# Median-threshold search rewritten with a counted bracket, first-layer stages split and reordered, exact fallback armed on the device-side flag count

A Trainium2 kernel in Tile, reviewed for correctness before it was run.

## The reference

~~~python
import numpy as np
import jax
import jax.numpy as jnp
def _softmax(x, axis=-1):
    return jax.nn.softmax(x, axis=axis)
def _gelu(x):
    return jax.nn.gelu(x, approximate=True)
def _silu(x):
    return jax.nn.silu(x)
def _sigmoid(x):
    return jax.nn.sigmoid(x)
def _layernorm(x, axis=-1, eps=1e-05):
    m = jnp.mean(x, axis=axis, keepdims=True)
    v = jnp.var(x, axis=axis, keepdims=True)
    return (x - m) / jnp.sqrt(v + eps)
def _scatter_add(tgt, idx, src, axis=0):
    return tgt.at[idx].add(src)
def _segment_sum(src, seg, n):
    return jax.ops.segment_sum(src, seg, n)
kernel_name = 'mk_sandwich_d1_jaxref_r8_d6efd1'
def setup_inputs(seed: int=0):
    np.random.seed(seed)
    _w = jnp.asarray
    def _L0_attn_setup():
        import jax, jax.numpy as jnp
        import numpy as np
        K_FACTOR = 0.5
        key = jax.random.key(seed)
        k1, k2, k3, k4 = jax.random.split(key, 4)
        B, S, H, I = (1, 256, 512, 1376)
        x = jax.random.normal(k1, (B, S, H), dtype=jnp.float32)
        w_gate = jax.random.normal(k2, (I, H), dtype=jnp.float32) * 0.02
        w_up = jax.random.normal(k3, (I, H), dtype=jnp.float32) * 0.02
        w_down = jax.random.normal(k4, (H, I), dtype=jnp.float32) * 0.02
        return {'x': x, 'w_gate': w_gate, 'w_up': w_up, 'w_down': w_down}
    _L0_attn_in = _L0_attn_setup()
    def _L0_ffn_setup():
        import jax, jax.numpy as jnp
        import numpy as np
        D = 512
        F = 1376
        B, S = (4, 256)
        key = jax.random.key(seed)
        k_x, k_g, k_u, k_d = jax.random.split(key, 4)
        scale = 0.02
        return {'x': jax.random.normal(k_x, (B, S, D), dtype=jnp.float32), 'W_gate': jax.random.normal(k_g, (F, D), dtype=jnp.float32) * scale, 'W_up': jax.random.normal(k_u, (F, D), dtype=jnp.float32) * scale, 'W_down': jax.random.normal(k_d, (D, F), dtype=jnp.float32) * scale}
    _L0_ffn_in = _L0_ffn_setup()
    _d = {'L0_attn_x': _L0_attn_in['x'], 'L0_attn_w_gate': _L0_attn_in['w_gate'], 'L0_attn_w_up': _L0_attn_in['w_up'], 'L0_attn_w_down': _L0_attn_in['w_down'], 'L0_ffn_W_gate': _L0_ffn_in['W_gate'], 'L0_ffn_W_up': _L0_ffn_in['W_up'], 'L0_ffn_W_down': _L0_ffn_in['W_down']}
    _x0 = _d['L0_attn_x']
    _d['L0_attn_x'] = jax.random.normal(jax.random.fold_in(jax.random.key(seed), 1), (4, 512, 512), dtype=_x0.dtype)
    del _x0
    return _d
def reference(L0_attn_x, L0_attn_w_gate, L0_attn_w_up, L0_attn_w_down, L0_ffn_W_gate, L0_ffn_W_up, L0_ffn_W_down):
    def _L0_attn_ref(x, w_gate, w_up, w_down):
        import jax, jax.numpy as jnp
        import numpy as np
        K_FACTOR = 0.5
        s = jax.nn.silu(jnp.einsum('bsh,ih->bsi', x, w_gate))
        B, S, I = s.shape
        k = int(K_FACTOR * I)
        _, idx = jax.lax.top_k(-jnp.abs(s), k)
        flat = s.reshape(B * S, I)
        rows = jnp.arange(B * S)[:, None]
        flat = flat.at[rows, idx.reshape(B * S, k)].set(0.0)
        s = flat.reshape(B, S, I)
        s = s * jnp.einsum('bsh,ih->bsi', x, w_up)
        return jnp.einsum('bsi,hi->bsh', s, w_down)
    def _L0_ffn_ref(x, W_gate, W_up, W_down):
        import jax, jax.numpy as jnp
        import numpy as np
        D = 512
        F = 1376
        B, S = (4, 256)
        out_shape = x.shape[:-1] + (W_down.shape[0],)
        xt = x.reshape(-1, x.shape[-1])
        up = xt @ W_up.T
        gate = jax.nn.silu(xt @ W_gate.T)
        y = gate * up @ W_down.T
        return y.reshape(out_shape)
    x = L0_attn_x
    x = x + _layernorm(_L0_attn_ref(_layernorm(x, axis=-1), L0_attn_w_gate, L0_attn_w_up, L0_attn_w_down), axis=-1)
    x = x + _layernorm(_L0_ffn_ref(_layernorm(x, axis=-1), L0_ffn_W_gate, L0_ffn_W_up, L0_ffn_W_down), axis=-1)
    return x
_drawn_inputs = setup_inputs
def setup_inputs(seed=0):
    import zlib
    import numpy as np
    out = dict(_drawn_inputs(seed))
    spreads = {}
    factors = {}
    for name, (base, spread) in spreads.items():
        noise = np.random.default_rng([zlib.crc32(name.encode()), seed]).standard_normal(out[name].shape)
        drawn = base * np.exp(spread * noise) if base else spread * noise
        out[name] = jnp.asarray(drawn.astype(out[name].dtype))
    for name, factor in factors.items():
        out[name] = (out[name] * factor).astype(out[name].dtype)
    return out
~~~

## The kernel before

This version passed the check below.

~~~python
from contextlib import ExitStack
import concourse.bass as bass
import concourse.tile as tile
from concourse import mybir
from concourse.bass import ts
from concourse.masks import make_identity
from concourse._compat import with_exitstack
F32 = mybir.dt.float32
BF16 = mybir.dt.bfloat16
I32 = mybir.dt.int32
AF = mybir.ActivationFunctionType
ALU = mybir.AluOpType
AX = mybir.AxisListType
P = 128
EPS = 1e-5
C0 = 0.79
DENS = 620.0
SPAN = 180.0
AIM = 4.0
STEPS = 5
@with_exitstack
def sandwich_kernel(
    ctx: ExitStack,
    tc: tile.TileContext,
    x: bass.AP,
    a_wg: bass.AP,
    a_wu: bass.AP,
    a_wd: bass.AP,
    f_wg: bass.AP,
    f_wu: bass.AP,
    f_wd: bass.AP,
    out: bass.AP,
):
    nc = tc.nc
    NT, H = x.shape
    I = a_wg.shape[1]
    K = int(0.5 * I)
    assert 2 * K == I
    NH = H // P
    NTT = NT // P
    TB = 4
    NI = (I + P - 1) // P
    isz = [min(P, I - i * P) for i in range(NI)]
    FULL = I // P
    CH = [(0, 464), (464, 456), (920, 456)]
    assert CH[-1][0] + CH[-1][1] == I
    N = TB * P
    const = ctx.enter_context(tc.tile_pool(name="const", bufs=1))
    small = ctx.enter_context(tc.tile_pool(name="small", bufs=6))
    psum = ctx.enter_context(tc.tile_pool(name="psum", bufs=2, space=bass.MemoryType.PSUM))
    ident = const.tile([P, P], F32, name="ident")
    make_identity(nc, ident)
    nhalf = const.tile([P, 1], F32, name="nhalf")
    nc.gpsimd.memset(nhalf, -0.5)
    onec = const.tile([P, 1], F32, name="onec")
    nc.gpsimd.memset(onec, 1.0)
    iota = const.tile([P, 10], F32, name="iota")
    for j in range(10):
        nc.gpsimd.memset(iota[:, j : j + 1], float(j - 1))
    flags = const.tile([P, NTT], F32, name="flags")
    xall = const.tile([P, NTT, H], F32, name="xall")
    def load_x(b):
        nc.sync.dma_start(
            xall[:, ts(b, TB), :],
            x[ts(b, TB * P), :].rearrange("(t p) h -> p t h", p=P),
        )
    def load_up(pool, wg_d, wu_d, layer):
        wg = pool.tile([P, NH, I], F32, tag="wg", name=f"wg{layer}")
        wu = pool.tile([P, NH, I], F32, tag="wu", name=f"wu{layer}")
        for c in range(NH):
            nc.sync.dma_start(wg[:, c, :], wg_d[ts(c, P), :])
        for c in range(NH):
            nc.sync.dma_start(wu[:, c, :], wu_d[ts(c, P), :])
        return wg, wu
    def load_down(pool, wd_d, layer):
        wd = pool.tile([P, NI, H], F32, tag="wd", name=f"wd{layer}")
        nc.sync.dma_start(
            wd[:, :FULL, :], wd_d[: FULL * P, :].rearrange("(c p) h -> p c h", p=P)
        )
        if FULL < NI:
            nc.sync.dma_start(wd[: isz[-1], FULL, :], wd_d[FULL * P :, :])
        return wd
    def layernorm(dst, src, nm):
        st = small.tile([P, 6], F32, tag="st", name=f"st_{nm}")
        nc.vector.bn_stats(st, src)
        mv = small.tile([P, 2], F32, tag="mv", name=f"mv_{nm}")
        nc.vector.bn_aggr(mv, st)
        ve = small.tile([P, 1], F32, tag="ve", name=f"ve_{nm}")
        nc.vector.tensor_scalar(ve, mv[:, 1:2], EPS, None, ALU.add)
        rs = small.tile([P, 1], F32, tag="rs", name=f"rs_{nm}")
        nc.gpsimd.tensor_tensor(rs, ve, nhalf, ALU.pow)
        nc.vector.tensor_scalar(dst, src, mv[:, 0:1], rs, ALU.subtract, ALU.mult)
    def normed_T(work, t, dst, nm):
        xn = work.tile([P, H], F32, tag="xn", name=f"xn_{nm}")
        layernorm(xn, xall[:, t, :], f"i{nm}")
        pt = psum.tile([P, 4, P], F32, tag="pt", name=f"pt_{nm}")
        for c in range(NH):
            nc.tensor.transpose(pt[:, c, :], xn[:, ts(c, P)], ident)
        nc.scalar.copy(dst, pt)
    def gate_up(work, t, wg, wu, v, p, acc, nm):
        xT = work.tile([P, NH, P], F32, tag="xT", name=f"xT_{nm}")
        normed_T(work, t, xT, f"a{nm}")
        for ci, (c0, cs) in enumerate(CH):
            pg = psum.tile([P, 512], F32, tag="pg", name=f"pg_{nm}_{ci}")
            pu = psum.tile([P, 512], F32, tag="pu", name=f"pu_{nm}_{ci}")
            for ps, w in ((pg, wg), (pu, wu)):
                for c in range(NH):
                    nc.tensor.matmul(
                        ps[:, :cs],
                        xT[:, c, :],
                        w[:, c, c0 : c0 + cs],
                        start=(c == 0),
                        stop=(c == NH - 1),
                    )
            s = work.tile([P, 464], F32, tag="s", name=f"s_{nm}_{ci}")
            nc.scalar.activation(s[:, :cs], pg[:, :cs], AF.Silu)
            nc.scalar.activation(
                v[:, c0 : c0 + cs], s[:, :cs], AF.Abs,
                accum_out=None if acc is None else acc[:, ci : ci + 1],
            )
            nc.vector.tensor_mul(p[:, c0 : c0 + cs], s[:, :cs], pu[:, :cs])
    def down1(work, t, h, wd, nm):
        hT = work.tile([P, NI, P], F32, tag="hT", name=f"hT_{nm}", bufs=1)
        for g0 in range(0, NI, 4):
            n = min(4, NI - g0)
            pt = psum.tile([P, 4, P], F32, tag="pt", name=f"ph_{nm}_{g0}")
            for k in range(n):
                i = g0 + k
                nc.tensor.transpose(
                    pt[: isz[i], k, :], h[:, i * P : i * P + isz[i]], ident
                )
            nf = n if g0 + n <= FULL else n - 1
            nc.scalar.copy(hT[:, g0 : g0 + nf, :], pt[:, :nf, :])
            if nf < n:
                nc.scalar.copy(hT[: isz[-1], NI - 1, :], pt[: isz[-1], nf, :])
        py = psum.tile([P, H], F32, tag="py", name=f"py_{nm}")
        for i in range(NI):
            nc.tensor.matmul(
                py,
                hT[: isz[i], i, :],
                wd[: isz[i], i, :],
                start=(i == 0),
                stop=(i == NI - 1),
            )
        z = work.tile([P, H], F32, tag="z", name=f"z_{nm}")
        layernorm(z, py, f"o{nm}")
        nc.gpsimd.tensor_add(xall[:, t, :], xall[:, t, :], z)
    def second_layer(work, big, wg, wu, wd, nm):
        def block_in(b):
            halves = [
                big.tile([P, 2, N], F32, tag="b5", name=f"xTb{nm}_{b}_{q}")
                for q in range(NH // 2)
            ]
            for k in range(TB):
                t = b * TB + k
                xn = work.tile([P, H], F32, tag="xn", name=f"xnb{nm}_{t}")
                layernorm(xn, xall[:, t, :], f"ib{nm}_{t}")
                pt = psum.tile([P, 4, P], F32, tag="pt", name=f"ptb{nm}_{t}")
                for c in range(NH):
                    nc.tensor.transpose(pt[:, c, :], xn[:, ts(c, P)], ident)
                for q, half in enumerate(halves):
                    nc.scalar.copy(half[:, :, ts(k, P)], pt[:, 2 * q : 2 * q + 2, :])
            return halves
        nxt = block_in(0)
        for b in range(NTT // TB):
            xT = nxt
            hT = []
            for i in range(NI):
                n = isz[i]
                if i % 2 == 0:
                    hT.append(big.tile([P, 2, N], F32, tag="b5", name=f"hTb{nm}_{b}_{i}"))
                pg = psum.tile([P, N], F32, tag="pg", name=f"fg{nm}_{b}_{i}")
                pu = psum.tile([P, N], F32, tag="pu", name=f"fu{nm}_{b}_{i}")
                for ps, w in ((pg, wg), (pu, wu)):
                    for c in range(NH):
                        nc.tensor.matmul(
                            ps[:n, :],
                            w[:, c, i * P : i * P + n],
                            xT[c // 2][:, c % 2, :],
                            start=(c == 0),
                            stop=(c == NH - 1),
                        )
                s = work.tile([P, N], F32, tag="sb", name=f"sb{nm}_{b}_{i}")
                nc.scalar.activation(s[:n, :], pg[:n, :], AF.Silu)
                nc.vector.tensor_mul(hT[i // 2][:n, i % 2, :], s[:n, :], pu[:n, :])
            if b + 1 < NTT // TB:
                nxt = block_in(b + 1)
            for k in range(TB):
                t = b * TB + k
                py = psum.tile([P, H], F32, tag="py", name=f"fy{nm}_{t}")
                for i in range(NI):
                    nc.tensor.matmul(
                        py,
                        hT[i // 2][: isz[i], i % 2, ts(k, P)],
                        wd[: isz[i], i, :],
                        start=(i == 0),
                        stop=(i == NI - 1),
                    )
                z = work.tile([P, H], F32, tag="z", name=f"fz{nm}_{t}")
                layernorm(z, py, f"f{nm}_{t}")
                o = work.tile([P, H], F32, tag="o", name=f"o{nm}_{t}")
                nc.gpsimd.tensor_add(o, xall[:, t, :], z)
                nc.sync.dma_start(out[ts(t, P), :], o)
    class Unit:
        def __init__(self, j, big, work, wg, wu, wd):
            self.j, self.big, self.work = j, big, work
            self.wg, self.wu, self.wd = wg, wu, wd
            self.tiles = [2 * j, 2 * j + 1]
        def prep(self):
            self.v, self.p = [], []
            acc = small.tile([P, 2, 3], F32, tag="acc", name=f"acc_{self.j}")
            for i, t in enumerate(self.tiles):
                v = self.big.tile([P, I], F32, tag="b5", name=f"v_{t}")
                p = self.big.tile([P, I], F32, tag="b5", name=f"p_{t}")
                gate_up(self.work, t, self.wg, self.wu, v, p, acc[:, i, :], f"{t}")
                self.v.append(v)
                self.p.append(p)
            self.acc = acc
        def search(self):
            j = self.j
            tot = small.tile([P, 2], F32, tag="tot", name=f"tot_{j}")
            nc.vector.tensor_reduce(tot, self.acc, AX.X, ALU.add)
            lo = small.tile([P, 2, 2], F32, tag="lo", name=f"lo_{j}")
            hi = small.tile([P, 2, 2], F32, tag="hi", name=f"hi_{j}")
            cur = small.tile([P, 2, 2], F32, tag="cur", name=f"cur_{j}")
            nc.gpsimd.memset(lo[:, 1, :], 2.0 * SPAN)
            nc.gpsimd.memset(hi[:, 1, :], -2.0 * SPAN)
            c0 = -C0 / I
            nc.vector.tensor_scalar(cur[:, 0, :], tot, c0, None, ALU.mult)
            nc.vector.tensor_scalar(
                lo[:, 0, :], tot, c0 * (1.0 - SPAN / DENS), None, ALU.mult
            )
            nc.vector.tensor_scalar(
                hi[:, 0, :], tot, c0 * (1.0 + SPAN / DENS), None, ALU.mult
            )
            for k in range(STEPS):
                nm = f"{j}_{k}"
                for i, v in enumerate(self.v):
                    junk = self.work.tile([P, I], BF16, tag="junka", name=f"ja_{nm}_{i}", bufs=1)
                    nc.scalar.activation(
                        junk, v, AF.Sign, bias=cur[:, 0, i : i + 1],
                        accum_out=cur[:, 1, i : i + 1],
                    )
                mlo = small.tile([P, 2], I32, tag="mlo", name=f"mlo_{nm}")
                mhi = small.tile([P, 2], I32, tag="mhi", name=f"mhi_{nm}")
                nc.vector.tensor_scalar(mlo, cur[:, 1, :], 0.0, None, ALU.is_gt)
                nc.vector.tensor_scalar(mhi, cur[:, 1, :], 0.0, None, ALU.is_le)
                for q in range(2):
                    nc.vector.copy_predicated(lo[:, q, :], mlo, cur[:, q, :])
                    nc.vector.copy_predicated(hi[:, q, :], mhi, cur[:, q, :])
                d = small.tile([P, 2, 2], F32, tag="d", name=f"d_{nm}")
                nc.vector.tensor_sub(d, hi, lo)
                r = small.tile([P, 2], F32, tag="r", name=f"r_{nm}")
                nc.vector.reciprocal(r, d[:, 1, :])
                nc.vector.scalar_tensor_tensor(
                    r, lo[:, 1, :], 2.0 * AIM, r, ALU.add, ALU.mult
                )
                nc.vector.tensor_mul(r, r, d[:, 0, :])
                cur = small.tile([P, 2, 2], F32, tag="cur", name=f"cur_{nm}")
                nc.vector.tensor_sub(cur[:, 0, :], lo[:, 0, :], r)
            fin = small.tile([P, 2], I32, tag="mhi", name=f"fin_{j}")
            nc.vector.tensor_scalar(fin, hi[:, 1, :], -14.5, None, ALU.is_gt)
            nc.vector.copy_predicated(cur[:, 0, :], fin, hi[:, 0, :])
            ext = small.tile([P, 2, 9], F32, tag="ext", name=f"ext_{j}")
            nc.vector.tensor_scalar(ext[:, :, 0], cur[:, 0, :], -1.0, None, ALU.mult)
            cnt = small.tile([P, 2], F32, tag="cnt", name=f"cnt_{j}")
            for i, v in enumerate(self.v):
                mk = self.work.tile([P, I], BF16, tag="mk", name=f"mk_{j}_{i}", bufs=1)
                nc.vector.tensor_scalar(
                    mk, v, ext[:, i, 0:1], None, ALU.is_lt, ALU.add,
                    accum_out=cnt[:, i : i + 1],
                )
                w = self.work.tile([P, I], F32, tag="w", name=f"w_{j}_{i}", bufs=1)
                nc.vector.tensor_mul(w, v, mk)
                nc.vector.max(ext[:, i, 1:9], w)
            e = small.tile([P, 2], F32, tag="e", name=f"e_{j}")
            nc.vector.tensor_scalar(e, cnt, float(-K), None, ALU.add)
            thr = small.tile([P, 2], F32, tag="thr", name=f"thr_{j}")
            nxt = small.tile([P, 2], F32, tag="nxt", name=f"nxt_{j}")
            for i, v in enumerate(self.v):
                pick = small.tile([P, 9], F32, tag="pick", name=f"pk_{j}_{i}")
                nc.vector.scalar_tensor_tensor(
                    pick[:, :8], iota[:, 1:9], e[:, i : i + 1], ext[:, i, :8],
                    ALU.is_equal, ALU.mult, accum_out=thr[:, i : i + 1],
                )
                pick = small.tile([P, 9], F32, tag="pick", name=f"pn_{j}_{i}")
                nc.vector.scalar_tensor_tensor(
                    pick, iota[:, 0:9], e[:, i : i + 1], ext[:, i, :],
                    ALU.is_equal, ALU.mult, accum_out=nxt[:, i : i + 1],
                )
            nc.vector.tensor_tensor(
                flags[:, 2 * j : 2 * j + 2], nxt, thr, ALU.is_ge
            )
            for i in range(2):
                p = self.p[i]
                nc.vector.scalar_tensor_tensor(
                    p, self.v[i], thr[:, i : i + 1], p, ALU.is_ge, ALU.mult
                )
        def finish(self):
            for i, t in enumerate(self.tiles):
                down1(self.work, t, self.p[i], self.wd, f"{t}")
    load_x(0)
    with ExitStack() as sctx:
        wpool = sctx.enter_context(tc.tile_pool(name="w", bufs=1))
        big = sctx.enter_context(tc.tile_pool(name="big", bufs=12))
        work = sctx.enter_context(tc.tile_pool(name="work", bufs=2))
        wg, wu = load_up(wpool, a_wg, a_wu, 0)
        wd = load_down(wpool, a_wd, 0)
        for b in range(1, NTT // TB):
            load_x(b)
        units = [Unit(j, big, work, wg, wu, wd) for j in range(NTT // 2)]
        units[0].prep()
        for j, u in enumerate(units):
            u.search()
            if j + 1 < len(units):
                units[j + 1].prep()
            if j > 0:
                units[j - 1].finish()
        units[-1].finish()
        bad = small.tile([P, 1], F32, tag="bad", name="bad")
        nc.vector.tensor_reduce(bad, flags, AX.X, ALU.add)
        pb = psum.tile([P, 512], F32, tag="pt", name="pbad")
        nc.tensor.matmul(pb[:1, :1], bad, onec, start=True, stop=True)
        badi = const.tile([1, 1], I32, name="badi")
        nc.vector.tensor_copy(badi, pb[:1, :1])
        wg, wu = load_up(wpool, f_wg, f_wu, 1)
        wd = load_down(wpool, f_wd, 1)
        second_layer(work, big, wg, wu, wd, "")
    nbad = nc.values_load(badi[0:1, 0:1], min_val=0, max_val=999999)
    with tc.If(nbad > 99999):
        general_path(
            tc, nc, x, a_wg, a_wu, a_wd, f_wg, f_wu, f_wd, load_x, load_up, load_down,
            gate_up, down1, second_layer, small, NTT, TB, I, K,
        )
def general_path(
    tc, nc, x, a_wg, a_wu, a_wd, f_wg, f_wu, f_wd, load_x, load_up, load_down,
    gate_up, down1, second_layer, small, NTT, TB, I, K,
):
    with ExitStack() as sctx:
        wpool = sctx.enter_context(tc.tile_pool(name="gw", bufs=1))
        big = sctx.enter_context(tc.tile_pool(name="gbig", bufs=12))
        work = sctx.enter_context(tc.tile_pool(name="gwork", bufs=1))
        ones = work.tile([P, I], BF16, tag="ones", name="g_ones")
        nc.gpsimd.memset(ones, 1.0)
        for b in range(NTT // TB):
            load_x(b)
        wg, wu = load_up(wpool, a_wg, a_wu, "g0")
        wd = load_down(wpool, a_wd, "g0")
        for t in range(NTT):
            v = big.tile([P, I], F32, tag="b5", name=f"gv_{t}")
            p = big.tile([P, I], F32, tag="b5", name=f"gp_{t}")
            gate_up(work, t, wg, wu, v, p, None, f"g{t}")
            T = small.tile([P, 1], I32, tag="gT", name=f"gT_{t}")
            nc.vector.memset(T, 0)
            mk = work.tile([P, I], BF16, tag="mk", name=f"gmk_{t}")
            def count(thr, nm):
                cnt = small.tile([P, 1], F32, tag="gcnt", name=f"gcnt_{nm}")
                nc.vector.tensor_scalar(
                    mk, v, thr, None, ALU.is_lt, ALU.add, accum_out=cnt
                )
                return cnt
            for bit in range(30, -1, -1):
                cand = small.tile([P, 1], I32, tag="gcand", name=f"gcand_{t}_{bit}")
                nc.vector.tensor_scalar(cand, T, 1 << bit, None, ALU.bitwise_or)
                cnt = count(cand.bitcast(F32), f"{t}_{bit}")
                ok = small.tile([P, 1], I32, tag="gok", name=f"gok_{t}_{bit}")
                nc.vector.tensor_scalar(ok, cnt, K - 0.5, None, ALU.is_lt)
                nc.vector.copy_predicated(T, ok, cand)
            thr = T.bitcast(F32)
            cnt = count(thr, f"{t}_l")
            neg = small.tile([P, 1], F32, tag="gneg", name=f"gneg_{t}")
            nc.vector.tensor_scalar(neg, cnt, float(-K), None, ALU.add)
            eq = work.tile([P, I], BF16, tag="geq", name=f"geq_{t}")
            nc.vector.tensor_scalar(eq, v, thr, None, ALU.is_equal)
            run = work.tile([P, I], F32, tag="w", name=f"grun_{t}")
            nc.vector.tensor_tensor_scan(run, ones, eq, neg, ALU.mult, ALU.add)
            nc.vector.scalar_tensor_tensor(mk, run, 0.0, eq, ALU.is_gt, ALU.mult)
            nc.vector.scalar_tensor_tensor(run, v, thr, mk, ALU.is_gt, ALU.add)
            nc.vector.tensor_mul(p, p, run)
            down1(work, t, p, wd, f"g{t}")
        wg, wu = load_up(wpool, f_wg, f_wu, "g1")
        wd = load_down(wpool, f_wd, "g1")
        second_layer(work, big, wg, wu, wd, "g")
def kernel(**inputs):
    import numpy as _np
    import concourse.bacc as _bacc
    from concourse.bass_utils import run_bass_kernel_spmd as _run
    x = _np.asarray(inputs["L0_attn_x"])
    B, S, H = x.shape
    named = [("x", x.reshape(B * S, H))]
    for name in (
        "L0_attn_w_gate",
        "L0_attn_w_up",
        "L0_attn_w_down",
        "L0_ffn_W_gate",
        "L0_ffn_W_up",
        "L0_ffn_W_down",
    ):
        named.append((name, _np.asarray(inputs[name]).T))
    nc = _bacc.Bacc("TRN2", target_bir_lowering=False, num_devices=1)
    arrays, args = {}, []
    for name, a in named:
        a = _np.ascontiguousarray(a)
        arrays[f"in_{name}_dram"] = a
        args.append(
            nc.dram_tensor(
                f"in_{name}_dram", a.shape, mybir.dt.from_np(a.dtype), kind="ExternalInput"
            ).ap()
        )
    args.append(nc.dram_tensor("out_0_dram", (B * S, H), F32, kind="ExternalOutput").ap())
    with tile.TileContext(nc) as tc:
        sandwich_kernel(tc, *args)
    r = _run(nc, [arrays], core_ids=[0])
    return r.results[0]["out_0_dram"].reshape(B, S, H)
~~~

## The change

The bracket search for each row's median |silu| now takes six ScalarE sign counts and derives the rank excess directly from the last upper bracket, so the separate VectorE counting pass goes away. The low and high bracket updates become two predicated copies over a broadcast mask, with the interpolation clamped so that it never leaves the bracket. The first layer is split into norm, products, search, turn and finish, so that a later unit's normalisation and an earlier unit's transposes can overlap the search. A second flag row reports values equal to the threshold, and any flag now sends the kernel to the exact bitwise path.

~~~diff
--- before.py
+++ after.py
@@ -16,9 +16,9 @@
 C0 = 0.79
 DENS = 620.0
 SPAN = 180.0
 AIM = 4.0
-STEPS = 5
+STEPS = 6
 @with_exitstack
 def sandwich_kernel(
     ctx: ExitStack,
     tc: tile.TileContext,
@@ -56,9 +56,9 @@
     nc.gpsimd.memset(onec, 1.0)
     iota = const.tile([P, 10], F32, name="iota")
     for j in range(10):
         nc.gpsimd.memset(iota[:, j : j + 1], float(j - 1))
-    flags = const.tile([P, NTT], F32, name="flags")
+    flags = const.tile([P, 2, NTT], F32, name="flags")
     xall = const.tile([P, NTT, H], F32, name="xall")
     def load_x(b):
         nc.sync.dma_start(
             xall[:, ts(b, TB), :],
@@ -89,18 +89,18 @@
         nc.vector.tensor_scalar(ve, mv[:, 1:2], EPS, None, ALU.add)
         rs = small.tile([P, 1], F32, tag="rs", name=f"rs_{nm}")
         nc.gpsimd.tensor_tensor(rs, ve, nhalf, ALU.pow)
         nc.vector.tensor_scalar(dst, src, mv[:, 0:1], rs, ALU.subtract, ALU.mult)
-    def normed_T(work, t, dst, nm):
+    def norm_in(work, t, nm):
+        xT = work.tile([P, NH, P], F32, tag="xT", name=f"xT_{nm}", bufs=4)
         xn = work.tile([P, H], F32, tag="xn", name=f"xn_{nm}")
         layernorm(xn, xall[:, t, :], f"i{nm}")
         pt = psum.tile([P, 4, P], F32, tag="pt", name=f"pt_{nm}")
         for c in range(NH):
             nc.tensor.transpose(pt[:, c, :], xn[:, ts(c, P)], ident)
-        nc.scalar.copy(dst, pt)
-    def gate_up(work, t, wg, wu, v, p, acc, nm):
-        xT = work.tile([P, NH, P], F32, tag="xT", name=f"xT_{nm}")
-        normed_T(work, t, xT, f"a{nm}")
+        nc.scalar.copy(xT, pt)
+        return xT
+    def gate_up(work, xT, wg, wu, v, p, acc, nm):
         for ci, (c0, cs) in enumerate(CH):
             pg = psum.tile([P, 512], F32, tag="pg", name=f"pg_{nm}_{ci}")
             pu = psum.tile([P, 512], F32, tag="pu", name=f"pu_{nm}_{ci}")
             for ps, w in ((pg, wg), (pu, wu)):
@@ -111,17 +111,17 @@
                         w[:, c, c0 : c0 + cs],
                         start=(c == 0),
                         stop=(c == NH - 1),
                     )
-            s = work.tile([P, 464], F32, tag="s", name=f"s_{nm}_{ci}")
+            s = work.tile([P, 512], F32, tag="s", name=f"s_{nm}_{ci}")
             nc.scalar.activation(s[:, :cs], pg[:, :cs], AF.Silu)
             nc.scalar.activation(
                 v[:, c0 : c0 + cs], s[:, :cs], AF.Abs,
                 accum_out=None if acc is None else acc[:, ci : ci + 1],
             )
             nc.vector.tensor_mul(p[:, c0 : c0 + cs], s[:, :cs], pu[:, :cs])
-    def down1(work, t, h, wd, nm):
-        hT = work.tile([P, NI, P], F32, tag="hT", name=f"hT_{nm}", bufs=1)
+    def turn(work, h, nm):
+        hT = work.tile([P, NI, P], F32, tag="hT", name=f"hT_{nm}", bufs=2)
         for g0 in range(0, NI, 4):
             n = min(4, NI - g0)
             pt = psum.tile([P, 4, P], F32, tag="pt", name=f"ph_{nm}_{g0}")
             for k in range(n):
@@ -132,8 +132,10 @@
             nf = n if g0 + n <= FULL else n - 1
             nc.scalar.copy(hT[:, g0 : g0 + nf, :], pt[:, :nf, :])
             if nf < n:
                 nc.scalar.copy(hT[: isz[-1], NI - 1, :], pt[: isz[-1], nf, :])
+        return hT
+    def down1(work, t, hT, wd, nm):
         py = psum.tile([P, H], F32, tag="py", name=f"py_{nm}")
         for i in range(NI):
             nc.tensor.matmul(
                 py,
@@ -179,9 +181,9 @@
                             xT[c // 2][:, c % 2, :],
                             start=(c == 0),
                             stop=(c == NH - 1),
                         )
-                s = work.tile([P, N], F32, tag="sb", name=f"sb{nm}_{b}_{i}")
+                s = work.tile([P, N], F32, tag="s", name=f"sb{nm}_{b}_{i}")
                 nc.scalar.activation(s[:n, :], pg[:n, :], AF.Silu)
                 nc.vector.tensor_mul(hT[i // 2][:n, i % 2, :], s[:n, :], pu[:n, :])
             if b + 1 < NTT // TB:
                 nxt = block_in(b + 1)
@@ -197,32 +199,33 @@
                         stop=(i == NI - 1),
                     )
                 z = work.tile([P, H], F32, tag="z", name=f"fz{nm}_{t}")
                 layernorm(z, py, f"f{nm}_{t}")
-                o = work.tile([P, H], F32, tag="o", name=f"o{nm}_{t}")
-                nc.gpsimd.tensor_add(o, xall[:, t, :], z)
-                nc.sync.dma_start(out[ts(t, P), :], o)
+                nc.gpsimd.tensor_add(z, xall[:, t, :], z)
+                nc.sync.dma_start(out[ts(t, P), :], z)
     class Unit:
         def __init__(self, j, big, work, wg, wu, wd):
             self.j, self.big, self.work = j, big, work
             self.wg, self.wu, self.wd = wg, wu, wd
             self.tiles = [2 * j, 2 * j + 1]
-        def prep(self):
+        def norm(self):
+            self.xT = [norm_in(self.work, t, f"{t}") for t in self.tiles]
+        def products(self):
             self.v, self.p = [], []
             acc = small.tile([P, 2, 3], F32, tag="acc", name=f"acc_{self.j}")
             for i, t in enumerate(self.tiles):
                 v = self.big.tile([P, I], F32, tag="b5", name=f"v_{t}")
                 p = self.big.tile([P, I], F32, tag="b5", name=f"p_{t}")
-                gate_up(self.work, t, self.wg, self.wu, v, p, acc[:, i, :], f"{t}")
+                gate_up(self.work, self.xT[i], self.wg, self.wu, v, p, acc[:, i, :], f"{t}")
                 self.v.append(v)
                 self.p.append(p)
             self.acc = acc
         def search(self):
             j = self.j
             tot = small.tile([P, 2], F32, tag="tot", name=f"tot_{j}")
             nc.vector.tensor_reduce(tot, self.acc, AX.X, ALU.add)
             lo = small.tile([P, 2, 2], F32, tag="lo", name=f"lo_{j}")
-            hi = small.tile([P, 2, 2], F32, tag="hi", name=f"hi_{j}")
+            hi = small.tile([P, 2, 2], F32, tag="cur", name=f"hi_{j}")
             cur = small.tile([P, 2, 2], F32, tag="cur", name=f"cur_{j}")
             nc.gpsimd.memset(lo[:, 1, :], 2.0 * SPAN)
             nc.gpsimd.memset(hi[:, 1, :], -2.0 * SPAN)
             c0 = -C0 / I
@@ -235,47 +238,43 @@
             )
             for k in range(STEPS):
                 nm = f"{j}_{k}"
                 for i, v in enumerate(self.v):
-                    junk = self.work.tile([P, I], BF16, tag="junka", name=f"ja_{nm}_{i}", bufs=1)
+                    junk = self.work.tile([P, I], BF16, tag="junk", name=f"ja_{nm}_{i}", bufs=1)
                     nc.scalar.activation(
                         junk, v, AF.Sign, bias=cur[:, 0, i : i + 1],
                         accum_out=cur[:, 1, i : i + 1],
                     )
-                mlo = small.tile([P, 2], I32, tag="mlo", name=f"mlo_{nm}")
-                mhi = small.tile([P, 2], I32, tag="mhi", name=f"mhi_{nm}")
-                nc.vector.tensor_scalar(mlo, cur[:, 1, :], 0.0, None, ALU.is_gt)
-                nc.vector.tensor_scalar(mhi, cur[:, 1, :], 0.0, None, ALU.is_le)
-                for q in range(2):
-                    nc.vector.copy_predicated(lo[:, q, :], mlo, cur[:, q, :])
-                    nc.vector.copy_predicated(hi[:, q, :], mhi, cur[:, q, :])
+                low = small.tile([P, 2], I32, tag="low", name=f"low_{nm}")
+                nc.vector.tensor_scalar(low, cur[:, 1, :], 0.0, None, ALU.is_gt)
+                both = low.unsqueeze(1).to_broadcast([P, 2, 2])
+                nc.vector.copy_predicated(lo, both, cur)
+                nc.vector.copy_predicated(cur, both, hi)
+                hi = cur
+                if k + 1 == STEPS:
+                    break
                 d = small.tile([P, 2, 2], F32, tag="d", name=f"d_{nm}")
                 nc.vector.tensor_sub(d, hi, lo)
                 r = small.tile([P, 2], F32, tag="r", name=f"r_{nm}")
                 nc.vector.reciprocal(r, d[:, 1, :])
                 nc.vector.scalar_tensor_tensor(
                     r, lo[:, 1, :], 2.0 * AIM, r, ALU.add, ALU.mult
                 )
-                nc.vector.tensor_mul(r, r, d[:, 0, :])
+                nc.vector.scalar_tensor_tensor(
+                    r, r, -1.0, d[:, 0, :], ALU.max, ALU.mult
+                )
                 cur = small.tile([P, 2, 2], F32, tag="cur", name=f"cur_{nm}")
                 nc.vector.tensor_sub(cur[:, 0, :], lo[:, 0, :], r)
-            fin = small.tile([P, 2], I32, tag="mhi", name=f"fin_{j}")
-            nc.vector.tensor_scalar(fin, hi[:, 1, :], -14.5, None, ALU.is_gt)
-            nc.vector.copy_predicated(cur[:, 0, :], fin, hi[:, 0, :])
-            ext = small.tile([P, 2, 9], F32, tag="ext", name=f"ext_{j}")
-            nc.vector.tensor_scalar(ext[:, :, 0], cur[:, 0, :], -1.0, None, ALU.mult)
-            cnt = small.tile([P, 2], F32, tag="cnt", name=f"cnt_{j}")
+            ext = small.tile([P, 2, 10], F32, tag="ext", name=f"ext_{j}")
+            nc.vector.tensor_scalar(ext[:, :, 0], hi[:, 0, :], -1.0, None, ALU.mult)
+            e = small.tile([P, 2], F32, tag="e", name=f"e_{j}")
+            nc.vector.tensor_scalar(e, hi[:, 1, :], -0.5, None, ALU.mult)
             for i, v in enumerate(self.v):
-                mk = self.work.tile([P, I], BF16, tag="mk", name=f"mk_{j}_{i}", bufs=1)
-                nc.vector.tensor_scalar(
-                    mk, v, ext[:, i, 0:1], None, ALU.is_lt, ALU.add,
-                    accum_out=cnt[:, i : i + 1],
-                )
                 w = self.work.tile([P, I], F32, tag="w", name=f"w_{j}_{i}", bufs=1)
-                nc.vector.tensor_mul(w, v, mk)
+                nc.vector.scalar_tensor_tensor(
+                    w, v, ext[:, i, 0:1], v, ALU.is_le, ALU.mult
+                )
                 nc.vector.max(ext[:, i, 1:9], w)
-            e = small.tile([P, 2], F32, tag="e", name=f"e_{j}")
-            nc.vector.tensor_scalar(e, cnt, float(-K), None, ALU.add)
             thr = small.tile([P, 2], F32, tag="thr", name=f"thr_{j}")
             nxt = small.tile([P, 2], F32, tag="nxt", name=f"nxt_{j}")
             for i, v in enumerate(self.v):
                 pick = small.tile([P, 9], F32, tag="pick", name=f"pk_{j}_{i}")
@@ -284,22 +283,25 @@
                     ALU.is_equal, ALU.mult, accum_out=thr[:, i : i + 1],
                 )
                 pick = small.tile([P, 9], F32, tag="pick", name=f"pn_{j}_{i}")
                 nc.vector.scalar_tensor_tensor(
-                    pick, iota[:, 0:9], e[:, i : i + 1], ext[:, i, :],
+                    pick, iota[:, 0:9], e[:, i : i + 1], ext[:, i, :9],
                     ALU.is_equal, ALU.mult, accum_out=nxt[:, i : i + 1],
                 )
-            nc.vector.tensor_tensor(
-                flags[:, 2 * j : 2 * j + 2], nxt, thr, ALU.is_ge
-            )
             for i in range(2):
                 p = self.p[i]
                 nc.vector.scalar_tensor_tensor(
                     p, self.v[i], thr[:, i : i + 1], p, ALU.is_ge, ALU.mult
                 )
+            nc.vector.tensor_tensor(flags[:, 0, 2 * j : 2 * j + 2], nxt, thr, ALU.is_ge)
+            nc.vector.tensor_tensor(
+                flags[:, 1, 2 * j : 2 * j + 2], ext[:, :, 1], ext[:, :, 0], ALU.is_ge
+            )
+        def turn(self):
+            self.hT = [turn(self.work, self.p[i], f"{t}") for i, t in enumerate(self.tiles)]
         def finish(self):
             for i, t in enumerate(self.tiles):
-                down1(self.work, t, self.p[i], self.wd, f"{t}")
+                down1(self.work, t, self.hT[i], self.wd, f"{t}")
     load_x(0)
     with ExitStack() as sctx:
         wpool = sctx.enter_context(tc.tile_pool(name="w", bufs=1))
         big = sctx.enter_context(tc.tile_pool(name="big", bufs=12))
@@ -308,34 +310,41 @@
         wd = load_down(wpool, a_wd, 0)
         for b in range(1, NTT // TB):
             load_x(b)
         units = [Unit(j, big, work, wg, wu, wd) for j in range(NTT // 2)]
-        units[0].prep()
+        n = len(units)
+        units[0].norm()
+        units[0].products()
+        units[1].norm()
         for j, u in enumerate(units):
             u.search()
-            if j + 1 < len(units):
-                units[j + 1].prep()
+            if j + 1 < n:
+                units[j + 1].products()
+            if j + 2 < n:
+                units[j + 2].norm()
             if j > 0:
+                units[j - 1].turn()
                 units[j - 1].finish()
+        units[-1].turn()
         units[-1].finish()
         bad = small.tile([P, 1], F32, tag="bad", name="bad")
-        nc.vector.tensor_reduce(bad, flags, AX.X, ALU.add)
+        nc.vector.tensor_reduce(bad, flags, AX.XY, ALU.add)
         pb = psum.tile([P, 512], F32, tag="pt", name="pbad")
         nc.tensor.matmul(pb[:1, :1], bad, onec, start=True, stop=True)
         badi = const.tile([1, 1], I32, name="badi")
         nc.vector.tensor_copy(badi, pb[:1, :1])
         wg, wu = load_up(wpool, f_wg, f_wu, 1)
         wd = load_down(wpool, f_wd, 1)
         second_layer(work, big, wg, wu, wd, "")
-    nbad = nc.values_load(badi[0:1, 0:1], min_val=0, max_val=999999)
-    with tc.If(nbad > 99999):
+    nbad = nc.values_load(badi[0:1, 0:1], min_val=0, max_val=2 * P * NTT)
+    with tc.If(nbad > 0):
         general_path(
             tc, nc, x, a_wg, a_wu, a_wd, f_wg, f_wu, f_wd, load_x, load_up, load_down,
-            gate_up, down1, second_layer, small, NTT, TB, I, K,
+            gate_up, norm_in, turn, down1, second_layer, small, NTT, TB, I, K,
         )
 def general_path(
     tc, nc, x, a_wg, a_wu, a_wd, f_wg, f_wu, f_wd, load_x, load_up, load_down,
-    gate_up, down1, second_layer, small, NTT, TB, I, K,
+    gate_up, norm_in, turn, down1, second_layer, small, NTT, TB, I, K,
 ):
     with ExitStack() as sctx:
         wpool = sctx.enter_context(tc.tile_pool(name="gw", bufs=1))
         big = sctx.enter_context(tc.tile_pool(name="gbig", bufs=12))
@@ -348,9 +357,9 @@
         wd = load_down(wpool, a_wd, "g0")
         for t in range(NTT):
             v = big.tile([P, I], F32, tag="b5", name=f"gv_{t}")
             p = big.tile([P, I], F32, tag="b5", name=f"gp_{t}")
-            gate_up(work, t, wg, wu, v, p, None, f"g{t}")
+            gate_up(work, norm_in(work, t, f"g{t}"), wg, wu, v, p, None, f"g{t}")
             T = small.tile([P, 1], I32, tag="gT", name=f"gT_{t}")
             nc.vector.memset(T, 0)
             mk = work.tile([P, I], BF16, tag="mk", name=f"gmk_{t}")
             def count(thr, nm):
@@ -376,9 +385,9 @@
             nc.vector.tensor_tensor_scan(run, ones, eq, neg, ALU.mult, ALU.add)
             nc.vector.scalar_tensor_tensor(mk, run, 0.0, eq, ALU.is_gt, ALU.mult)
             nc.vector.scalar_tensor_tensor(run, v, thr, mk, ALU.is_gt, ALU.add)
             nc.vector.tensor_mul(p, p, run)
-            down1(work, t, p, wd, f"g{t}")
+            down1(work, t, turn(work, p, f"g{t}"), wd, f"g{t}")
         wg, wu = load_up(wpool, f_wg, f_wu, "g1")
         wd = load_down(wpool, f_wd, "g1")
         second_layer(work, big, wg, wu, wd, "g")
 def kernel(**inputs):
~~~

## The check

The check is the build for the chip, then a run in the instruction-level simulator with its race detector on. The run must end, and the outputs must be finite and agree with the reference within bounds. The ways it can end:

A. it passes
B. a data race: two accesses to the same memory (SBUF, PSUM or DRAM) that nothing orders, a PSUM bank conflict among them
C. a semaphore race: a wait that different increments can meet, or an increment or clear that is not ordered with a wait and can change what the wait sees
D. deadlock or hang: instructions wait on each other for ever, whether the build finds the cycle, the simulator stops, or the run times out
E. NaN or inf turns up in an output or on the way
F. wrong values: finite, but they differ from the reference by more than the check allows
G. a read of memory that was never written or still holds another tile's data, or an access out of bounds
H. the build refuses the kernel: no space, an operand or instruction that the hardware rules do not allow, or a check of the builder such as low-precision accumulation
I. the chip stops the program with an error

## The review, before the run

**Space.** In `work`, `xT` grows by 4096 B and `hT` by 5632 B per partition. Merging `sb` into `s` and dropping `o` and `mk` save 3712, 4096 and 2752 B, a net of about −832 B. `flags` adds 64 B, and `small` loses four tags for one new one. The main scope is therefore smaller than the version that built. In the fallback, `gwork` rises to about 39 KB but stays below the main `work`, and its pools open after the main ones close. PSUM remains four tags times two banks.

**Slots, in program order.**
- `b5`, 12 slots: `products()` of unit j+1 can reuse the slots of unit j−2, whose `turn()` was emitted one trip earlier. At most ten tiles are live.
- `xT`, 4 slots: `units[j + 2].norm()` follows `units[j + 1].products()`, and the slots it needs belong to unit j, already consumed.
- `hT`, 2 slots: each `turn()` is followed by its `finish()` before the next `turn()`.
- `cur`, 6 slots: seven tiles per unit including `hi`, but only the old `hi` and the current `cur` are live together.
- `junk` and `w` have one slot each, written and drained in order.

Every tag is feasible in emission order, so no slot cycle appears.

**Ordering.** ScalarE reads `cur[:, 0, i]` as bias and writes `cur[:, 1, i]`. `low` reads the sums before `copy_predicated(cur, both, hi)` overwrites `cur`. These are tracked tile accesses. The in-place `nc.gpsimd.tensor_add(z, ...)` is followed by a DMA from `z`, which holds the slot until it lands. `norm()` reads the `xall` tiles of unit j+2 while `finish()` writes those of unit j−1, which are disjoint.

**Search algebra.** With S = #above − #below, S > 0 moves `lo`. Otherwise `cur` becomes `hi`; where `low` holds, `cur` receives the old `hi`. The pair (−t, S) therefore always stays matched. `lo[:, 1]` > 0 and `hi[:, 1]` ≤ 0 always, so the reciprocal never sees zero. The factor is −(lo+8)/(lo−hi), and the max with −1 keeps the new point in the bracket.

Once the excess is 0 to 7 it stays usable: at 4 or less the same point is probed again up to rounding, and at 5 to 7 a failed probe only moves `lo`.

**Threshold pick.** `e = -0.5*S` equals below − 688 when no value equals t. `ext[0]` is t and `ext[1:9]` holds the eight largest values ≤ t, so `thr = ext[e]` for 0..7 and `nxt = ext[e+1]`. An excess beyond 7, an unevaluated `hi` (e = 180) or a half-integer e gives 0 ≥ 0, which is flagged. An even number of ties is caught by `ext[:, :, 1] >= ext[:, :, 0]`. Column 9 of `ext` is never read.

**Flags.** All 2×16 columns are written over eight units, and `AX.XY` reduces them to one column. The largest sum is 2·128·16 = 4096, which matches `max_val`.

**Shapes and names.** `low` [P,2] becomes a [P,2,2] mask with a zero step, matching `lo` and `cur`. The method `turn` calls the enclosing function, because method bodies skip class scope. The main and `g` tile names do not collide.

**Least trusted place.** `tc.If(nbad > 0)` can now be taken, while the old limit 99999 could never be reached. About 620 counts per unit of relative change times an fp32 step near 1e-7 over 2048 rows gives roughly a tenth of a chance for each kind of tie, plus a few rows that might not converge.

Read through, the fallback is sound. It reloads `xall`, builds the K-th smallest bit pattern, and breaks ties in index order by the scan. It rewrites all of `out`. Its remaining exposure is the second write of `out` and the longer run.

A: 0.87, B: 0.02, C: 0.01, D: 0.02, E: 0.01, F: 0.03, G: 0.01, H: 0.03, I: 0.00
Forecast: A

## The result

The version passed the check. It also gave the right result on a Trainium2 chip.

## An earlier try

An earlier version of this change read memory that it had not written, or went out of bounds:

~~~text
RuntimeError: Attempt to read data for sbuf tensor flags_84 (id: 10) accessed memory that's partially uninitialized
~~~

From that version to this one:

~~~diff
--- before.py
+++ after.py
@@ -17,7 +17,7 @@
 DENS = 620.0
 SPAN = 180.0
 AIM = 4.0
-STEPS = 5
+STEPS = 6
 @with_exitstack
 def sandwich_kernel(
     ctx: ExitStack,
@@ -57,7 +57,7 @@
     iota = const.tile([P, 10], F32, name="iota")
     for j in range(10):
         nc.gpsimd.memset(iota[:, j : j + 1], float(j - 1))
-    flags = const.tile([P, NTT], F32, name="flags")
+    flags = const.tile([P, 2, NTT], F32, name="flags")
     xall = const.tile([P, NTT, H], F32, name="xall")
     def load_x(b):
         nc.sync.dma_start(
@@ -81,25 +81,25 @@
             nc.sync.dma_start(wd[: isz[-1], FULL, :], wd_d[FULL * P :, :])
         return wd
     def layernorm(dst, src, nm):
-        st = small.tile([P, 6], F32, tag="st", bufs=3, name=f"st_{nm}")
+        st = small.tile([P, 6], F32, tag="st", name=f"st_{nm}")
         nc.vector.bn_stats(st, src)
-        mv = small.tile([P, 2], F32, tag="mv", bufs=3, name=f"mv_{nm}")
+        mv = small.tile([P, 2], F32, tag="mv", name=f"mv_{nm}")
         nc.vector.bn_aggr(mv, st)
-        ve = small.tile([P, 1], F32, tag="ve", bufs=3, name=f"ve_{nm}")
+        ve = small.tile([P, 1], F32, tag="ve", name=f"ve_{nm}")
         nc.vector.tensor_scalar(ve, mv[:, 1:2], EPS, None, ALU.add)
-        rs = small.tile([P, 1], F32, tag="rs", bufs=3, name=f"rs_{nm}")
+        rs = small.tile([P, 1], F32, tag="rs", name=f"rs_{nm}")
         nc.gpsimd.tensor_tensor(rs, ve, nhalf, ALU.pow)
         nc.vector.tensor_scalar(dst, src, mv[:, 0:1], rs, ALU.subtract, ALU.mult)
-    def normed_T(work, t, dst, nm):
+    def norm_in(work, t, nm):
+        xT = work.tile([P, NH, P], F32, tag="xT", name=f"xT_{nm}", bufs=4)
         xn = work.tile([P, H], F32, tag="xn", name=f"xn_{nm}")
         layernorm(xn, xall[:, t, :], f"i{nm}")
         pt = psum.tile([P, 4, P], F32, tag="pt", name=f"pt_{nm}")
         for c in range(NH):
             nc.tensor.transpose(pt[:, c, :], xn[:, ts(c, P)], ident)
-        nc.scalar.copy(dst, pt)
-    def gate_up(work, t, wg, wu, v, p, acc, nm):
-        xT = work.tile([P, NH, P], F32, tag="xT", name=f"xT_{nm}")
-        normed_T(work, t, xT, f"a{nm}")
+        nc.scalar.copy(xT, pt)
+        return xT
+    def gate_up(work, xT, wg, wu, v, p, acc, nm):
         for ci, (c0, cs) in enumerate(CH):
             pg = psum.tile([P, 512], F32, tag="pg", name=f"pg_{nm}_{ci}")
             pu = psum.tile([P, 512], F32, tag="pu", name=f"pu_{nm}_{ci}")
@@ -112,15 +112,15 @@
                         start=(c == 0),
                         stop=(c == NH - 1),
                     )
-            s = work.tile([P, 464], F32, tag="s", name=f"s_{nm}_{ci}")
+            s = work.tile([P, 512], F32, tag="s", name=f"s_{nm}_{ci}")
             nc.scalar.activation(s[:, :cs], pg[:, :cs], AF.Silu)
             nc.scalar.activation(
                 v[:, c0 : c0 + cs], s[:, :cs], AF.Abs,
                 accum_out=None if acc is None else acc[:, ci : ci + 1],
             )
             nc.vector.tensor_mul(p[:, c0 : c0 + cs], s[:, :cs], pu[:, :cs])
-    def down1(work, t, h, wd, nm):
-        hT = work.tile([P, NI, P], F32, tag="hT", name=f"hT_{nm}", bufs=1)
+    def turn(work, h, nm):
+        hT = work.tile([P, NI, P], F32, tag="hT", name=f"hT_{nm}", bufs=2)
         for g0 in range(0, NI, 4):
             n = min(4, NI - g0)
             pt = psum.tile([P, 4, P], F32, tag="pt", name=f"ph_{nm}_{g0}")
@@ -133,6 +133,8 @@
             nc.scalar.copy(hT[:, g0 : g0 + nf, :], pt[:, :nf, :])
             if nf < n:
                 nc.scalar.copy(hT[: isz[-1], NI - 1, :], pt[: isz[-1], nf, :])
+        return hT
+    def down1(work, t, hT, wd, nm):
         py = psum.tile([P, H], F32, tag="py", name=f"py_{nm}")
         for i in range(NI):
             nc.tensor.matmul(
@@ -180,7 +182,7 @@
                             start=(c == 0),
                             stop=(c == NH - 1),
                         )
-                s = work.tile([P, N], F32, tag="sb", name=f"sb{nm}_{b}_{i}")
+                s = work.tile([P, N], F32, tag="s", name=f"sb{nm}_{b}_{i}")
                 nc.scalar.activation(s[:n, :], pg[:n, :], AF.Silu)
                 nc.vector.tensor_mul(hT[i // 2][:n, i % 2, :], s[:n, :], pu[:n, :])
             if b + 1 < NTT // TB:
@@ -198,31 +200,32 @@
                     )
                 z = work.tile([P, H], F32, tag="z", name=f"fz{nm}_{t}")
                 layernorm(z, py, f"f{nm}_{t}")
-                o = work.tile([P, H], F32, tag="o", name=f"o{nm}_{t}")
-                nc.gpsimd.tensor_add(o, xall[:, t, :], z)
-                nc.sync.dma_start(out[ts(t, P), :], o)
+                nc.gpsimd.tensor_add(z, xall[:, t, :], z)
+                nc.sync.dma_start(out[ts(t, P), :], z)
     class Unit:
         def __init__(self, j, big, work, wg, wu, wd):
             self.j, self.big, self.work = j, big, work
             self.wg, self.wu, self.wd = wg, wu, wd
             self.tiles = [2 * j, 2 * j + 1]
-        def prep(self):
+        def norm(self):
+            self.xT = [norm_in(self.work, t, f"{t}") for t in self.tiles]
+        def products(self):
             self.v, self.p = [], []
-            acc = small.tile([P, 2, 3], F32, tag="acc", bufs=3, name=f"acc_{self.j}")
+            acc = small.tile([P, 2, 3], F32, tag="acc", name=f"acc_{self.j}")
             for i, t in enumerate(self.tiles):
                 v = self.big.tile([P, I], F32, tag="b5", name=f"v_{t}")
                 p = self.big.tile([P, I], F32, tag="b5", name=f"p_{t}")
-                gate_up(self.work, t, self.wg, self.wu, v, p, acc[:, i, :], f"{t}")
+                gate_up(self.work, self.xT[i], self.wg, self.wu, v, p, acc[:, i, :], f"{t}")
                 self.v.append(v)
                 self.p.append(p)
             self.acc = acc
         def search(self):
             j = self.j
-            tot = small.tile([P, 2], F32, tag="tot", bufs=3, name=f"tot_{j}")
+            tot = small.tile([P, 2], F32, tag="tot", name=f"tot_{j}")
             nc.vector.tensor_reduce(tot, self.acc, AX.X, ALU.add)
             lo = small.tile([P, 2, 2], F32, tag="lo", name=f"lo_{j}")
-            hi = small.tile([P, 2, 2], F32, tag="hi", name=f"hi_{j}")
-            cur = small.tile([P, 2, 2], F32, tag="cur", bufs=20, name=f"cur_{j}")
+            hi = small.tile([P, 2, 2], F32, tag="cur", name=f"hi_{j}")
+            cur = small.tile([P, 2, 2], F32, tag="cur", name=f"cur_{j}")
             nc.gpsimd.memset(lo[:, 1, :], 2.0 * SPAN)
             nc.gpsimd.memset(hi[:, 1, :], -2.0 * SPAN)
             c0 = -C0 / I
@@ -236,45 +239,41 @@
             for k in range(STEPS):
                 nm = f"{j}_{k}"
                 for i, v in enumerate(self.v):
-                    junk = self.work.tile([P, I], BF16, tag="junka", name=f"ja_{nm}_{i}", bufs=1)
+                    junk = self.work.tile([P, I], BF16, tag="junk", name=f"ja_{nm}_{i}", bufs=1)
                     nc.scalar.activation(
                         junk, v, AF.Sign, bias=cur[:, 0, i : i + 1],
                         accum_out=cur[:, 1, i : i + 1],
                     )
-                mlo = small.tile([P, 2], I32, tag="mlo", name=f"mlo_{nm}")
-                mhi = small.tile([P, 2], I32, tag="mhi", name=f"mhi_{nm}")
-                nc.vector.tensor_scalar(mlo, cur[:, 1, :], 0.0, None, ALU.is_gt)
-                nc.vector.tensor_scalar(mhi, cur[:, 1, :], 0.0, None, ALU.is_le)
-                for q in range(2):
-                    nc.vector.copy_predicated(lo[:, q, :], mlo, cur[:, q, :])
-                    nc.vector.copy_predicated(hi[:, q, :], mhi, cur[:, q, :])
-                d = small.tile([P, 2, 2], F32, tag="d", bufs=3, name=f"d_{nm}")
+                low = small.tile([P, 2], I32, tag="low", name=f"low_{nm}")
+                nc.vector.tensor_scalar(low, cur[:, 1, :], 0.0, None, ALU.is_gt)
+                both = low.unsqueeze(1).to_broadcast([P, 2, 2])
+                nc.vector.copy_predicated(lo, both, cur)
+                nc.vector.copy_predicated(cur, both, hi)
+                hi = cur
+                if k + 1 == STEPS:
+                    break
+                d = small.tile([P, 2, 2], F32, tag="d", name=f"d_{nm}")
                 nc.vector.tensor_sub(d, hi, lo)
-                r = small.tile([P, 2], F32, tag="r", bufs=3, name=f"r_{nm}")
+                r = small.tile([P, 2], F32, tag="r", name=f"r_{nm}")
                 nc.vector.reciprocal(r, d[:, 1, :])
                 nc.vector.scalar_tensor_tensor(
                     r, lo[:, 1, :], 2.0 * AIM, r, ALU.add, ALU.mult
                 )
-                nc.vector.tensor_mul(r, r, d[:, 0, :])
-                cur = small.tile([P, 2, 2], F32, tag="cur", bufs=20, name=f"cur_{nm}")
+                nc.vector.scalar_tensor_tensor(
+                    r, r, -1.0, d[:, 0, :], ALU.max, ALU.mult
+                )
+                cur = small.tile([P, 2, 2], F32, tag="cur", name=f"cur_{nm}")
                 nc.vector.tensor_sub(cur[:, 0, :], lo[:, 0, :], r)
-            fin = small.tile([P, 2], I32, tag="mhi", name=f"fin_{j}")
-            nc.vector.tensor_scalar(fin, hi[:, 1, :], -14.5, None, ALU.is_gt)
-            nc.vector.copy_predicated(cur[:, 0, :], fin, hi[:, 0, :])
-            ext = small.tile([P, 2, 9], F32, tag="ext", name=f"ext_{j}")
-            nc.vector.tensor_scalar(ext[:, :, 0], cur[:, 0, :], -1.0, None, ALU.mult)
-            cnt = small.tile([P, 2], F32, tag="cnt", name=f"cnt_{j}")
+            ext = small.tile([P, 2, 10], F32, tag="ext", name=f"ext_{j}")
+            nc.vector.tensor_scalar(ext[:, :, 0], hi[:, 0, :], -1.0, None, ALU.mult)
+            e = small.tile([P, 2], F32, tag="e", name=f"e_{j}")
+            nc.vector.tensor_scalar(e, hi[:, 1, :], -0.5, None, ALU.mult)
             for i, v in enumerate(self.v):
-                mk = self.work.tile([P, I], BF16, tag="mk", name=f"mk_{j}_{i}", bufs=1)
-                nc.vector.tensor_scalar(
-                    mk, v, ext[:, i, 0:1], None, ALU.is_lt, ALU.add,
-                    accum_out=cnt[:, i : i + 1],
-                )
                 w = self.work.tile([P, I], F32, tag="w", name=f"w_{j}_{i}", bufs=1)
-                nc.vector.tensor_mul(w, v, mk)
+                nc.vector.scalar_tensor_tensor(
+                    w, v, ext[:, i, 0:1], v, ALU.is_le, ALU.mult
+                )
                 nc.vector.max(ext[:, i, 1:9], w)
-            e = small.tile([P, 2], F32, tag="e", name=f"e_{j}")
-            nc.vector.tensor_scalar(e, cnt, float(-K), None, ALU.add)
             thr = small.tile([P, 2], F32, tag="thr", name=f"thr_{j}")
             nxt = small.tile([P, 2], F32, tag="nxt", name=f"nxt_{j}")
             for i, v in enumerate(self.v):
@@ -285,20 +284,23 @@
                 )
                 pick = small.tile([P, 9], F32, tag="pick", name=f"pn_{j}_{i}")
                 nc.vector.scalar_tensor_tensor(
-                    pick, iota[:, 0:9], e[:, i : i + 1], ext[:, i, :],
+                    pick, iota[:, 0:9], e[:, i : i + 1], ext[:, i, :9],
                     ALU.is_equal, ALU.mult, accum_out=nxt[:, i : i + 1],
                 )
-            nc.vector.tensor_tensor(
-                flags[:, 2 * j : 2 * j + 2], nxt, thr, ALU.is_ge
-            )
             for i in range(2):
                 p = self.p[i]
                 nc.vector.scalar_tensor_tensor(
                     p, self.v[i], thr[:, i : i + 1], p, ALU.is_ge, ALU.mult
                 )
+            nc.vector.tensor_tensor(flags[:, 0, 2 * j : 2 * j + 2], nxt, thr, ALU.is_ge)
+            nc.vector.tensor_tensor(
+                flags[:, 1, 2 * j : 2 * j + 2], ext[:, :, 1], ext[:, :, 0], ALU.is_ge
+            )
+        def turn(self):
+            self.hT = [turn(self.work, self.p[i], f"{t}") for i, t in enumerate(self.tiles)]
         def finish(self):
             for i, t in enumerate(self.tiles):
-                down1(self.work, t, self.p[i], self.wd, f"{t}")
+                down1(self.work, t, self.hT[i], self.wd, f"{t}")
     load_x(0)
     with ExitStack() as sctx:
         wpool = sctx.enter_context(tc.tile_pool(name="w", bufs=1))
@@ -308,17 +310,24 @@
         wd = load_down(wpool, a_wd, 0)
         for b in range(1, NTT // TB):
             load_x(b)
-        units = [Unit(j, big, work, wg, wu, wd) for j in range(3)]
-        units[0].prep()
+        units = [Unit(j, big, work, wg, wu, wd) for j in range(NTT // 2)]
+        n = len(units)
+        units[0].norm()
+        units[0].products()
+        units[1].norm()
         for j, u in enumerate(units):
             u.search()
-            if j + 1 < len(units):
-                units[j + 1].prep()
+            if j + 1 < n:
+                units[j + 1].products()
+            if j + 2 < n:
+                units[j + 2].norm()
             if j > 0:
+                units[j - 1].turn()
                 units[j - 1].finish()
+        units[-1].turn()
         units[-1].finish()
         bad = small.tile([P, 1], F32, tag="bad", name="bad")
-        nc.vector.tensor_reduce(bad, flags, AX.X, ALU.add)
+        nc.vector.tensor_reduce(bad, flags, AX.XY, ALU.add)
         pb = psum.tile([P, 512], F32, tag="pt", name="pbad")
         nc.tensor.matmul(pb[:1, :1], bad, onec, start=True, stop=True)
         badi = const.tile([1, 1], I32, name="badi")
@@ -326,15 +335,15 @@
         wg, wu = load_up(wpool, f_wg, f_wu, 1)
         wd = load_down(wpool, f_wd, 1)
         second_layer(work, big, wg, wu, wd, "")
-    nbad = nc.values_load(badi[0:1, 0:1], min_val=0, max_val=999999)
-    with tc.If(nbad > 99999):
+    nbad = nc.values_load(badi[0:1, 0:1], min_val=0, max_val=2 * P * NTT)
+    with tc.If(nbad > 0):
         general_path(
             tc, nc, x, a_wg, a_wu, a_wd, f_wg, f_wu, f_wd, load_x, load_up, load_down,
-            gate_up, down1, second_layer, small, NTT, TB, I, K,
+            gate_up, norm_in, turn, down1, second_layer, small, NTT, TB, I, K,
         )
 def general_path(
     tc, nc, x, a_wg, a_wu, a_wd, f_wg, f_wu, f_wd, load_x, load_up, load_down,
-    gate_up, down1, second_layer, small, NTT, TB, I, K,
+    gate_up, norm_in, turn, down1, second_layer, small, NTT, TB, I, K,
 ):
     with ExitStack() as sctx:
         wpool = sctx.enter_context(tc.tile_pool(name="gw", bufs=1))
@@ -349,7 +358,7 @@
         for t in range(NTT):
             v = big.tile([P, I], F32, tag="b5", name=f"gv_{t}")
             p = big.tile([P, I], F32, tag="b5", name=f"gp_{t}")
-            gate_up(work, t, wg, wu, v, p, None, f"g{t}")
+            gate_up(work, norm_in(work, t, f"g{t}"), wg, wu, v, p, None, f"g{t}")
             T = small.tile([P, 1], I32, tag="gT", name=f"gT_{t}")
             nc.vector.memset(T, 0)
             mk = work.tile([P, I], BF16, tag="mk", name=f"gmk_{t}")
@@ -377,7 +386,7 @@
             nc.vector.scalar_tensor_tensor(mk, run, 0.0, eq, ALU.is_gt, ALU.mult)
             nc.vector.scalar_tensor_tensor(run, v, thr, mk, ALU.is_gt, ALU.add)
             nc.vector.tensor_mul(p, p, run)
-            down1(work, t, p, wd, f"g{t}")
+            down1(work, t, turn(work, p, f"g{t}"), wd, f"g{t}")
         wg, wu = load_up(wpool, f_wg, f_wu, "g1")
         wd = load_down(wpool, f_wd, "g1")
         second_layer(work, big, wg, wu, wd, "g")
~~~

## Why

**Flag coverage, the one place an earlier try decides.** The earlier version declared `flags = const.tile([P, NTT], F32, name="flags")` and built its units with `for j in range(3)`. With NTT = 16, three units wrote 2·3 = 6 of the 16 columns. The only reader, `nc.vector.tensor_reduce(bad, flags, AX.X, ALU.add)`, takes all 16, and the simulator stopped with "accessed memory that's partially uninitialized".

The present version uses `range(NTT // 2)`, which is eight units. Each writes two columns in row 0 and two in row 1, so 8·2·2 = 32 elements cover `[P, 2, NTT]`. The reduction over `AX.XY` finds every byte written. Growing `flags` to two rows while writing only one would bring the same error back (not run).

**Column 9 of `ext`.** The tile widened to ten columns and only 0 to 8 are written. Both picks stop in time: `ext[:, i, :8]` and `ext[:, i, :9]`. Keeping the old `ext[:, i, :]` would have put ten columns, one of them unwritten, against nine of `iota` (not run).

**The bracket alias.** `low` is taken from `cur[:, 1, :]`. Then `copy_predicated(lo, both, cur)` reads `cur`, and only afterwards does `copy_predicated(cur, both, hi)` overwrite it and `hi = cur` rename it. Tile orders these by their accesses to the same tiles.

Each pair of point and sign sum therefore moves together, with `lo[:, 1]` positive and `hi[:, 1]` at most zero. Swapping the two copies would let `lo` take the upper bracket's value. The two sums could then be equal, and `reciprocal` would see zero (not run).

**Rank.** With no value equal to t, below = 688 − S/2, so `e = -0.5*S` is the excess over K = 688. `thr` is `ext[e]` and `nxt` is `ext[e+1]`. An excess above 7 or a half-integer picks nothing, and 0 ≥ 0 raises the flag. An even number of ties gives `ext[:, :, 1]` equal to `ext[:, :, 0]`, which the second row catches.

**Slots.**
- `cur` has six slots and seven tiles per unit, but two at most are needed together.
- `b5` has twelve. Around `products()` of unit j+1, ten can be held: four of unit j+1, four of unit j while its search runs, and the two `p` tiles of unit j−1.
- `xT` has four. `norm()` of unit j+2 comes after `products()` of unit j has used its pair.
- `hT` has `bufs=2` because `turn()` fills two tiles before `finish()` reads either. With one slot, the second fill would need a slot that only later-coded matmuls free. Whether the build could reorder around that is not shown.

**In-place output.** `nc.gpsimd.tensor_add(z, xall[:, t, :], z)` is followed by the DMA from the same `z`. The DMA is an access to that tile, so its slot is not reused before it ends.

**What stays open.** No run shows whether `tc.If(nbad > 0)` was taken. The pass shows a right output for the data tried. It does not show that the fallback body ran, nor how often rows are flagged on other data.

## On a chip

A simulator pass leaves open how the chip's own Silu values order near the median. The chip run shown gave the right result, so any difference in order did not spoil that run. Whether the fallback branch was taken on the chip rests on nothing shown.

## The review in hindsight

The forecast was right. The step that counts most is "All 2×16 columns are written over eight units, and `AX.XY` reduces them to one column." The earlier try failed exactly on that coverage, with six of sixteen columns written, and the review closed it by counting units against columns.

The bracket argument also holds: the review read the two predicated copies in order and kept each point with its sum. The ten-tile count for `b5` agrees with the code.

One flaw is real. On the fallback, the review gave "roughly a tenth of a chance for each kind of tie, plus a few rows that might not converge". Even one row that does not converge sets a flag and takes the branch, so the second half, if it came true, would outweigh the tie estimate. The tie estimate had a count behind it; the second half had none, and no run shown settles it. The forecast did not lean on it, because the fallback was read through as well.

## What to carry to other kernels

When a tile is filled piece by piece over a loop and then reduced whole, multiply the trips by the elements written per trip and compare with the tile's full extent. Repeat the count when the loop bound or the tile's shape changes: three units instead of eight were enough to stop the earlier try. When a guard that could never fire is replaced by one that can, read the guarded body as new code, since a pass may not show that it ran.
